# A change to a kernel

A Trainium2 kernel in raw Bass. Each change is traced through the code before it is run; then its result is given, and at the end why.

## The inputs

From the reference program:

~~~python
kernel_name = 'mk_xattn_ffn_d4_seqx_r4_756ab0'
~~~

The reference program's inputs, by name, type and shape:

~~~text
x: float32 [16, 256, 256]
ctx_2048: float32 [16, 256, 512]
itok_Bx1_68_817: int32 [16, 1]
mask_BxS2_if0: int32 [16, 256]
mask_BxS2_ik0: int32 [16, 256]
mask_BxS2_fk1: float32 [16, 256]
L0_xattn_b: float32 [256]
L0_ffn_router_w: float32 [256, 8]
L0_ffn_w1: float32 [8, 256, 1024]
L0_ffn_w2: float32 [8, 1024, 256]
L0_ffn_bias: float32 [1, 1, 256]
L1_xattn_W_in: float32 [256, 256]
L1_xattn_b_in: float32 [256]
L1_xattn_g_res: float32 [256]
L1_xattn_g_init: float32 [512]
L1_ffn_gate_w: float32 [8, 256]
L1_ffn_w_gate: float32 [8, 256, 352]
L1_ffn_w_up: float32 [8, 256, 352]
L1_ffn_w_down: float32 [8, 352, 256]
L1_ffn_sw_gate: float32 [256, 352]
L1_ffn_sw_up: float32 [256, 352]
L1_ffn_sw_down: float32 [352, 256]
L1_ffn_shared_gate_w: float32 [1, 256]
L2_xattn_b: float32 [1]
L2_ffn_n1_w: float32 [256]
L2_ffn_n2_w: float32 [256]
L2_ffn_wq: float32 [256, 256]
L2_ffn_wk: float32 [256, 256]
L2_ffn_wv: float32 [256, 256]
L2_ffn_wo: float32 [256, 256]
L2_ffn_qn_w: float32 [16]
L2_ffn_kn_w: float32 [16]
L2_ffn_gate_w: float32 [4, 256]
L2_ffn_e0_up: float32 [512, 256]
L2_ffn_e0_down: float32 [256, 512]
L2_ffn_e1_w1: float32 [512, 256]
L2_ffn_e1_w2: float32 [512, 256]
L2_ffn_e1_down: float32 [256, 512]
L2_ffn_e2_l1: float32 [512, 256]
L2_ffn_e2_l2: float32 [512, 512]
L2_ffn_e2_l3: float32 [512, 512]
L2_ffn_e2_l4: float32 [256, 512]
L2_ffn_e3_down: float32 [256, 256]
L2_ffn_e3_up: float32 [512, 256]
L2_ffn_e3_out: float32 [256, 512]
L3_xattn_W_src: float32 [512, 512]
L3_xattn_b_src: float32 [512]
L3_xattn_W_tgt: float32 [256, 256]
L3_xattn_b_tgt: float32 [256]
L3_xattn_W_out: float32 [256, 512]
L3_xattn_b_out: float32 [256]
L3_ffn_weight: float32 [256, 256]
L3_ffn_bias: float32 [256]
~~~

## The kernel

This version passes the check below. Parts that the changes do not touch are left out, as marked.

~~~python
from contextlib import ExitStack
import numpy as np
import concourse.bass as bass
from concourse import mybir
P = 128
F32 = mybir.dt.float32
BF16 = mybir.dt.bfloat16
I32 = mybir.dt.int32
U32 = mybir.dt.uint32
ALU = mybir.AluOpType
ACT = mybir.ActivationFunctionType
AX = mybir.AxisListType
# ... lines 13 to 15 left out
NT = B * S // P
# ... lines 17 to 52 left out
    def sem(self, name):
        s = self.nc.alloc_semaphore(name=f"{self.name}_{name}")
        self.sems.append(s)
        return s
# ... lines 57 to 60 left out
    GQ = NT // NQ
# ... lines 62 to 142 left out
    def on_vector(self, dve, before=lambda dve, q: None, after=lambda dve: None):
# ... lines 144 to 165 left out
    def on_pool(self, pool, before=lambda pool, q: None):
# ... lines 167 to 251 left out
        on = [st.sb(f"on{i}", [P, TB, P]) for i in range(2)]
# ... lines 253 to 1569 left out
def fp8_stage(nc, g, io, xn, out):
    GQ = 8
    with Stage(nc, "fp8") as st:
# ... lines 1573 to 1575 left out
        scl, inv, left, part, am_hi, am_lo, s_hi, s_lo = (st.sb(n, [P, 2]) for n in (
            "scl", "inv", "left", "part", "am_hi", "am_lo", "s_hi", "s_lo"))
# ... lines 1578 to 1591 left out
        with nc.Block() as block:
# ... lines 1593 to 1614 left out
            def _(dve):
# ... lines 1616 to 1619 left out
                    dve.wait_ge(step, n[0])
                nc.vector.tensor_reduce(mx[:, 0:1], xn[:, :, :].rearrange("p t d -> p (t d)"), AX.X, ALU.max,
                                        apply_absolute_value=True).then_inc(maxed, 1)
                dve.wait_ge(loaded, 32)
                nc.vector.tensor_reduce(mx[:, 1:2], wf[:, :, :].rearrange("p t d -> p (t d)"), AX.X, ALU.max,
                                        apply_absolute_value=True).then_inc(maxed, 1)
                dve.wait_ge(all_max, 1)
                then(nc.vector.tensor_scalar(am[:, :], amax[:, :], 1e-12, None, ALU.max))
                then(nc.vector.reciprocal(inv[:, :], am[:, :]))
                then(nc.vector.tensor_scalar(scl[:, :], inv[:, :], FP8_MAX, None, ALU.mult))
                for v, v_hi, v_lo in ((am, am_hi, am_lo), (scl, s_hi, s_lo)):
                    then(nc.vector.tensor_scalar(v_hi[:, :].bitcast(U32), v[:, :].bitcast(U32), 0xFFFFF000, None,
                                                 ALU.bitwise_and))
                    then(nc.vector.tensor_tensor(v_lo[:, :], v[:, :], v_hi[:, :], ALU.subtract))
                then(nc.vector.memset(left[:, :], FP8_MAX))
                for a, b in ((am_hi, s_hi), (am_hi, s_lo), (am_lo, s_hi), (am_lo, s_lo)):
                    then(nc.vector.tensor_tensor(part[:, :], a[:, :], b[:, :], ALU.mult))
                    then(nc.vector.tensor_tensor(left[:, :], left[:, :], part[:, :], ALU.subtract))
                then(nc.vector.tensor_tensor(left[:, :], left[:, :], inv[:, :], ALU.mult))
                then(nc.vector.tensor_tensor(scl[:, :], scl[:, :], left[:, :], ALU.add))
                then(nc.vector.reciprocal(inv[:, :], scl[:, :]))
                then(nc.vector.tensor_tensor(unscale[:, :], inv[:, 0:1], inv[:, 1:2], ALU.mult))
                def rounds(dst, src, sc, v, e):
                    then(nc.vector.tensor_scalar(v, src, sc, None, ALU.mult))
                    then(nc.vector.tensor_scalar(e.bitcast(U32), v.bitcast(U32), 0x7F800000, None, ALU.bitwise_and))
                    then(nc.vector.tensor_scalar(e, e, 2.0 ** -6, 1.5 * 2.0 ** 20, ALU.max, ALU.mult))
                    then(nc.vector.tensor_tensor(v, v, e, ALU.add))
                    return nc.vector.tensor_tensor(dst, v, e, ALU.subtract)
                rounds(wq[:, :, :], wf[:, :, :], scl[:, 1:2], yw[:, :, :], ew[:, :, :]).then_inc(w_rounded, 1)
                def add(t):
                    dve.wait_ge(multiplied, t + 1)
                    dve.wait_ge(biased, t // GQ + 1)
                    nc.vector.scalar_tensor_tensor(g.x[:, t, :], Y[t % 2][:, 0:D], unscale[:, 0:1], g.x[:, t, :],
                                                   ALU.mult, ALU.add).then_inc(added, 1)
                for q in range(NT // GQ):
                    if q:
                        dve.wait_ge(rounded, q)
                    if q >= 2:
                        dve.wait_ge(turned, (q - 1) * GQ)
                    rounds(xq[q % 2][:, :, :], xn[:, q * GQ:(q + 1) * GQ, :], scl[:, 0:1], y[0][:, :, :],
                           ex[0][:, :, :]).then_inc(rounded, 1)
                    if q:
                        for t in range((q - 1) * GQ, q * GQ):
                            add(t)
                for t in range(NT - GQ, NT):
                    add(t)
            @block.tensor
            def _(pe):
                pe.wait_ge(ident_set, 1)
                pe.wait_ge(w_rounded, 1)
                for t in range(NT + 1):
                    if t < NT:
                        pe.wait_ge(rounded, t // GQ + 1)
                        if t >= 2:
                            pe.wait_ge(copied, t - 1)
                        for k in range(KD):
                            m = pe.transpose(T[t % 2][:, k, :], xq[t // GQ % 2][:, t % GQ, k * P:k * P + P],
                                             ident_b[:, :])
                        m.then_inc(turned, 1)
                    if t:
                        b = t - 1
                        pe.wait_ge(copied, b + 1)
                        if b >= 2:
                            pe.wait_ge(added, b - 1)
                        for k in range(KD):
                            m = pe.matmul(Y[b % 2][:, 0:D], xqT[b % 2][:, k, :], wq[:, k, :], start=(k == 0),
                                          stop=(k == KD - 1))
                        m.then_inc(multiplied, 1)
            @block.scalar
            def _(act):
                for t in range(NT):
                    act.wait_ge(turned, t + 1)
                    if t >= 2:
                        act.wait_ge(multiplied, t - 1)
                    nc.scalar.activation(xqT[t % 2][:, :, :], T[t % 2][:, :, :], ACT.Copy).then_inc(copied, 1)
class Dispatch:
    def __init__(self, own, name, blocks=False):
        self.write_row = [own.sb(f"{name}_write{i}", [P, NT], I32) for i in range(2)]
        self.read_row = [own.sb(f"{name}_read{i}", [P, NT], I32) for i in range(2)]
        self.weight = [own.sb(f"{name}_weight{i}", [P, NT]) for i in range(2)]
# ... lines 1700 to 1706 stand in the diff
        self.parts = st.sb("parts", [P, NT, 2 * D], F16)
        self.s_hi, self.s_lo, self.sent = st.sem("s_hi"), st.sem("s_lo"), st.sem("sent")
    def hi_parts(self, nc, act):
        for t in range(0, NT, self.GQ):
            nc.scalar.activation(self.parts[:, t:t + self.GQ, 0:D], self.xn[:, t:t + self.GQ, :], ACT.Copy
                                 ).then_inc(self.s_hi, 1)
    def lo_parts(self, nc, dve):
        for t in range(0, NT, self.GQ):
            dve.wait_ge(self.s_hi, t // self.GQ + 1)
            nc.vector.tensor_tensor(self.parts[:, t:t + self.GQ, D:2 * D], self.xn[:, t:t + self.GQ, :],
                                    self.parts[:, t:t + self.GQ, 0:D], ALU.subtract).then_inc(self.s_lo, 1)
    def send(self, nc, pool):
        for t in range(NT):
# ... lines 1720 to 1725 stand in the diff
                ).then_inc(self.sent, 16)
        pool.wait_ge(self.sent, 2 * NT * 16)
def dispatch_stage(nc, name, send, pack):
    with Stage(nc, name) as st:
        send.place(st)
        pack.place(st)
        with nc.Block() as block:
            @block.sync
            def _(sp):
                pack.move(sp)
            @block.scalar
            def _(act):
                send.hi_parts(nc, act)
                pack.hi_parts(nc, act)
            @block.vector
            def _(dve):
                send.lo_parts(nc, dve)
                pack.lo_parts(nc, dve)
            @block.gpsimd
            def _(pool):
                pack.fill(nc)
                send.send(nc, pool)
def turn_rows_stage(nc, g, name, rows, n_rows, hi, lo):
    LT = 4
    n_loads = n_rows // (LT * P)
    with Stage(nc, name) as st:
        rb = [st.sb(f"rb{i}", [P, LT, 2 * D], F16) for i in range(4)]
        ident_h = st.sb("ident_h", [P, P], F16)
        ps = [[st.ps(f"ps{i}{r}", [P, KD, LT, P], F16) for r in range(2)] for i in range(4)]
        rows_in = [st.sem(f"rows_in{i}") for i in range(4)]
        ident_set, turned, hi_done, lo_done = (st.sem(n) for n in ("ident_set", "turned", "hi_done", "lo_done"))
        with nc.Block() as block:
            @block.sync
            def _(sp):
                for n in range(n_loads):
                    if n >= 4:
                        sp.wait_ge(turned, n - 3)
                    sp.dma_start(rb[n % 4][:, :, :],
                                 rows[n * LT * P:(n + 1) * LT * P, :].rearrange("(t p) d -> p t d", p=P)
                                 ).then_inc(rows_in[n % 4], 16)
            @block.gpsimd
            def _(pool):
                nc.gpsimd.tensor_copy(ident_h[:, :], g.ident[:, :]).then_inc(ident_set, 1)
            @block.tensor
            def _(pe):
                pe.wait_ge(ident_set, 1)
                for n in range(n_loads):
                    pe.wait_ge(rows_in[n % 4], (n // 4 + 1) * 16)
                    if n >= 4:
                        pe.wait_ge(hi_done, n - 3)
                        pe.wait_ge(lo_done, n - 3)
                    for r in range(2):
                        for k in range(KD):
                            for u in range(LT):
                                m = pe.transpose(ps[n % 4][r][:, k, u, :],
                                                 rb[n % 4][:, u, r * D + k * P:r * D + (k + 1) * P], ident_h[:, :])
                    m.then_inc(turned, 1)
            @block.scalar
            def _(act):
                for n in range(n_loads):
                    act.wait_ge(turned, n + 1)
                    nc.scalar.activation(hi[:, :, n * LT * P:(n + 1) * LT * P],
                                         ps[n % 4][0][:, :, :, :].rearrange("p k u q -> p k (u q)"), ACT.Copy
                                         ).then_inc(hi_done, 1)
            @block.vector
            def _(dve):
                for n in range(n_loads):
                    dve.wait_ge(turned, n + 1)
                    nc.vector.tensor_copy(lo[:, :, n * LT * P:(n + 1) * LT * P],
                                          ps[n % 4][1][:, :, :, :].rearrange("p k u q -> p k (u q)")
                                          ).then_inc(lo_done, 1)
class Project:
    RING = 4
    def __init__(self, ctx, w, bias, out, mask):
        self.ctx, self.w, self.bias, self.out, self.mask = ctx, w, bias, out, mask
    def place(self, st, g):
        KC, N = DC // P, 2 * D
        self.g = g
        self.wf = st.sb("c_wf", [P, KC, N])
        self.wh, self.wl = st.sb("c_wh", [P, KC, N], F16), st.sb("c_wl", [P, KC, N], F16)
        self.bf, self.bh = st.sb("c_bf", [P, N]), st.sb("c_bh", [P, N], F16)
        self.brow, self.ones = st.sb("c_brow", [P, N], F16), st.sb("c_ones", [P, P], F16)
        self.scale = st.sb("c_scale", [P, NT])
        self.cb = [st.sb(f"c_cb{i}", [P, TB, DC]) for i in range(3)]
        self.hi = [st.sb(f"c_hi{i}", [P, KC, P], F16) for i in range(self.RING)]
# ... lines 1811 to 1909 left out
def combine_stage(nc, g, name, to, rows, norm, project=None):
# ... lines 1911 to 2039 left out
    to = g.to[0]
# ... lines 2041 to 2060 left out
    to = g.to[1]
# ... lines 2062 to 2164 left out
        g.to = [Dispatch(st, "first"), Dispatch(st, "second", blocks=True)]
# ... lines 2166 to 2231 left out
~~~

## The check

Each version is built for the chip and then run in the instruction-level simulator with its race detector on. The run must end, and the outputs must be finite and agree with the reference within bounds. A version can fail by a data race, a semaphore race, a deadlock, NaN or inf, wrong values, a read of memory that it has not written, or a refusal by the build. The simulator fills memory that was never written with NaN and refuses most reads of bytes that still belong to an earlier tile. The race detector takes semaphore waits and drains, with what follows from them, as order. Queue order serves between TensorE's matmuls and transposes, except in the row-tile case below; on another engine it does not order a compute instruction's write after an earlier compute instruction's read, whatever the distance. It also counts as data races, when nothing orders them, two engines on one PSUM bank and 32-partition quadrant, reads included; two matmuls from different row tiles of one tiling mode into one bank and quadrant; and two Pool instructions in which different Q7 cores both read or both write the same 16 partitions, the cores being counted from each operand's start partition. A wait on an engine's compute instruction covers its earlier compute instructions. Most reads of SBUF or PSUM bytes last written under another tensor's name are refused, padding included.

## Change 1, to the kernel above

~~~diff
--- before.py
+++ after.py
@@ -1700,7 +1700,7 @@
         if blocks:
             self.weight_row = own.sb(f"{name}_weight_row", [P, BLOCKS], I32)
 class Send:
-    GQ = 4
+    GQ, DEEP = 4, 3
     def __init__(self, xn, to, rows):
         self.xn, self.to, self.rows = xn, to, rows
     def place(self, st):
@@ -1720,6 +1720,9 @@
             if t % self.GQ == 0:
                 pool.wait_ge(self.s_lo, t // self.GQ + 1)
             for i in range(2):
+                n = 2 * t + i
+                if n >= self.DEEP:
+                    pool.wait_ge(self.sent, (n - self.DEEP + 1) * 16)
                 nc.gpsimd.indirect_dma_start(
                     self.rows[:, :], bass.IndirectOffsetOnAxis(ap=self.to.write_row[i][:, t:t + 1], axis=0),
                     self.parts[:, t, :], None, bounds_check=self.rows.shape[0] - 1, oob_is_err=False
~~~

### Trace

1. The hunks, in order.
 - Hunk 1: `class Send` changes `GQ = 4` to `GQ, DEEP = 4, 3`. It touches class attributes only, and GQ keeps the value 4.
 - Hunk 2: inside `for i in range(2)` of `send`, it adds `n = 2 * t + i` and, for `n >= self.DEEP`, `pool.wait_ge(self.sent, (n - self.DEEP + 1) * 16)`. It touches the semaphore `sent` on the Pool queue. No buffer, bank, shape or index changes.

2. Does the attribute change alter other users of GQ? `hi_parts`, `lo_parts` and `t % self.GQ` still see 4. `self.DEEP` resolves through the class. The local `n` is assigned before both of its uses and hides nothing in the printed `send`. This place closes.

3. Can the new wait hang? The running totals are:
 - n=0,1,2 (t=0 i=0, t=0 i=1, t=1 i=0): no wait; three scatters are issued, with total increment 48.
 - n=3 (t=1, i=1): waits for 16 with 48 issued.
 - n=4 (t=2, i=0): waits for 32 with 64 issued.
 - n=8 (t=4, i=0): first `pool.wait_ge(self.s_lo, 2)`, then 96 with 128 issued.
 - last, n = 2*NT-1: waits for (2*NT-3)*16 with (2*NT-1)*16 issued.
 
 Each target is 32 below what has already been issued, so each is reachable. `s_hi` and `s_lo` come from ACT and DVE, neither of which waits on `sent` in the printed lines. The final `pool.wait_ge(self.sent, 2 * NT * 16)` equals the full total. No cycle forms.

4. Do the data accesses change? Each scatter still reads `self.parts[:, t, :]` after `pool.wait_ge(self.s_lo, t // self.GQ + 1)`, and `lo_parts` waits on `s_hi` before its subtract. At t=4 the value s_lo >= 2 covers rows 4 to 7, D:2*D directly and 0:D through s_hi >= 2. Nothing rewrites `parts` in the printed lines, so no slot reuse depends on the new wait. The scatters' overlap in `rows` can only shrink. No new data hazard appears.

5. Which increments can meet the new wait? Every scatter ends in `.then_inc(self.sent, 16)` on the one semaphore. At n=3 the wait is `sent >= 16`. Scatters 0, 1 and 2 have all been issued, and no wait stands between them. The value 16 can come from scatter 0 completing, from scatter 1, from scatter 2, or from a mixture of per-engine increments.

6. Does being on one Pool queue fix the order of those increments? The Trainium skill's page "DMA: Bandwidth & Descriptors" says that a DMA's 16 counts are posted by SDMA engines that finish independently, and that with two DMAs in flight on one semaphore a wait for an intermediate multiple can pass before the earlier one has landed. It asks for one semaphore per in-flight slot. Queue issue therefore does not make the first 16 belong to scatter 0.

7. Does the wait become unambiguous later? At n=4 the wait is for 32 with scatters 0 to 3 issued. The wait at n=3 proved only that 16 counts had arrived, not whose they were. Scatters 1, 2 and 3 can supply counts as well as 0. At n=8 the target is 96 out of 128 issued, so two scatters' worth may be missing, and these may be any of those still unfinished. The ambiguity repeats up to n = 2*NT-1.

8. How did the code before the change use this semaphore? Its only printed wait was for 2*NT*16, the sum of all increments, which needs every scatter complete and has one meaning. The other printed DMA ring, `rows_in[n % 4]`, has one semaphore per slot. Its reload waits on `turned`, which follows PE's wait for the earlier load, so each of those semaphores has one DMA in flight. Neither form resembles an intermediate target with three DMAs outstanding.

9. Would harmless data excuse the wait? By step 4 nothing reads or overwrites anything on its strength, so results would stay right. The check, however, runs with the race detector, and a wait that different increments can meet is a fault of its own.

10. Weighing: no hang, no unwritten read, no new operand and no wrong value follow. The remaining fault is the Pool wait at n=3, `sent >= 16` with three unordered scatters each adding 16. It is present in the structure on every schedule and is met in the first `dispatch_stage` send. The forecast is a semaphore race on `sent`. What stays uncertain is whether the detector treats increments from a single Pool DMA queue as ordered.

Verdict before the run: it fails with a semaphore race (chance of passing: 18 in 100).

### Result

The version failed with a semaphore race.

~~~text
SemaphoreRace: Pool (I-6818) waits for semaphore $122 l0d_sent >= 16, which can be met by Pool (I-6809) (incremented it to 16) and also by Pool (I-6815) (incremented it to 48): on hardware the wait may pass after either.
~~~

## Trying a fix

Step 5 found it, and step 6 names the cure. I-6818 is the wait at n=3 for l0d_sent ($122) >= 16; I-6809 and I-6815, whose increments make 16 and 48, are scatters 0 and 2. Each of the DEEP slots needs its own semaphore.

~~~diff
--- before.py
+++ after.py
@@ -1706,5 +1706,6 @@
     def place(self, st):
         self.parts = st.sb("parts", [P, NT, 2 * D], F16)
-        self.s_hi, self.s_lo, self.sent = st.sem("s_hi"), st.sem("s_lo"), st.sem("sent")
+        self.s_hi, self.s_lo = st.sem("s_hi"), st.sem("s_lo")
+        self.sent = [st.sem(f"sent_slot{i}") for i in range(self.DEEP)]
     def hi_parts(self, nc, act):
         for t in range(0, NT, self.GQ):
@@ -1723,10 +1724,11 @@
                 n = 2 * t + i
                 if n >= self.DEEP:
-                    pool.wait_ge(self.sent, (n - self.DEEP + 1) * 16)
+                    pool.wait_ge(self.sent[n % self.DEEP], n // self.DEEP * 16)
                 nc.gpsimd.indirect_dma_start(
                     self.rows[:, :], bass.IndirectOffsetOnAxis(ap=self.to.write_row[i][:, t:t + 1], axis=0),
                     self.parts[:, t, :], None, bounds_check=self.rows.shape[0] - 1, oob_is_err=False
-                ).then_inc(self.sent, 16)
-        pool.wait_ge(self.sent, 2 * NT * 16)
+                ).then_inc(self.sent[n % self.DEEP], 16)
+        for i in range(self.DEEP):
+            pool.wait_ge(self.sent[i], (2 * NT + self.DEEP - 1 - i) // self.DEEP * 16)
 def dispatch_stage(nc, name, send, pack):
     with Stage(nc, name) as st:
~~~

Before scatter n, slot n % DEEP has received exactly n // DEEP increments of 16, so each wait needs all of them and the next comes after it. The final waits round up per slot and together count 2 * NT scatters. The new risks are two more semaphores per Send and a left-out line that uses `sent` as a single semaphore; both look small. Data accesses and the depth of three stay as they were. Chance of passing: 92 in 100.

The patched version passed the check.

The pass confirms that one semaphore per slot removes the race, and that no left-out line that the check reaches needs `sent` as a single semaphore; the version was not run on a chip. The patch cures the fault: each wait now means that scatter n - 3 has completed. It keeps `DEEP` at 3 and gives up only two more semaphores per `Send`. No other printed place shows the slip; `rows_in` already has one per slot.

## Why change 1 failed

The rule is in the message, and the Trainium skill's page "DMA: Bandwidth & Descriptors" agrees: where a wait is meant for one of several DMAs in flight, each slot in flight needs a semaphore of its own. Before the change the only printed wait on `sent` was the full `2 * NT * 16`, which needs every scatter complete.

On a chip the early wait could let more scatters overlap than intended. No printed line rewrites `parts` or relies on a particular scatter, and the full-total wait remains, so only the checker objects; a chip run was not run.

The trace in hindsight. The forecast was right, by the right cause. Steps 5 and 6 decided it, and step 6 already named the repair. The counts in step 3 and the comparisons in step 8 hold. The result settles the doubt in step 10: increments of DMAs from the one Pool queue are not taken as ordered. The claim in step 9 that the results stay right was not tested by itself: the failing version stopped at the race, and the patched version has different waits.

To carry over. When a change adds an intermediate wait on a semaphore that several DMAs in flight increment, check that each increment the wait does not count is ordered after the wait or after the increments that it counts, even if all come from one queue and no data depends on it. One semaphore per slot in flight gives that here; a wait for all that has been issued on the semaphore would also be safe.
